# A change to a kernel

A Trainium2 kernel in raw Bass. Each change is traced through the code before it is run; then its result is given, and at the end why.

## The inputs

The reference program's inputs, by name, type and shape:

~~~text
x: float32 [16, 256, 512]
ctx_1024: float32 [16, 256, 512]
L0_attn_W_Q: float32 [16, 512, 64]
L0_attn_b_Q: float32 [16, 64]
L0_attn_W_K: float32 [16, 512, 64]
L0_attn_b_K: float32 [16, 64]
L0_attn_W_V: float32 [16, 512, 64]
L0_attn_b_V: float32 [16, 64]
L0_attn_W_O: float32 [16, 64, 512]
L0_attn_b_O: float32 [512]
L0_xattn_Wq: float32 [512, 512]
L0_xattn_Wk: float32 [512, 512]
L0_xattn_Wv: float32 [512, 512]
L0_xattn_Wo: float32 [512, 512]
L0_ffn_gate_w: float32 [32, 512]
L0_ffn_gate_b: float32 [32]
L0_ffn_w1: float32 [32, 513, 2048]
L0_ffn_w2: float32 [32, 2049, 512]
L1_attn_Wq: float32 [512, 512]
L1_attn_bq: float32 [512]
L1_attn_Wk: float32 [512, 512]
L1_attn_bk: float32 [512]
L1_attn_Wv: float32 [512, 512]
L1_attn_bv: float32 [512]
L1_xattn_Wq: float32 [512, 512]
L1_xattn_bq: float32 [512]
L1_xattn_Wk: float32 [512, 512]
L1_xattn_bk: float32 [512]
L1_xattn_Wv: float32 [512, 512]
L1_xattn_bv: float32 [512]
L1_xattn_Wo: float32 [512, 512]
L1_xattn_bo: float32 [512]
L1_ffn_weight: float32 [512, 512]
L1_ffn_bias: float32 [512]
~~~

## The kernel

This version passes the check below. Parts that the changes do not touch are left out, as marked.

~~~python
from contextlib import ExitStack
import numpy as np
import concourse.bass as bass
from concourse import mybir
F32 = mybir.dt.float32
F32R = mybir.dt.float32r
BF16 = mybir.dt.bfloat16
F16 = mybir.dt.float16
FP8 = mybir.dt.float8e4
ALU = mybir.AluOpType
ACT = mybir.ActivationFunctionType
AX = mybir.AxisListType
P = 128
D = 512
KD = D // P
S = 256
T = S // P
H = 16
EPS = 1e-5
ROPE_BASE = 10000.0
class Phase:
    def __init__(self, nc, name, used):
        self.nc, self.name, self.ctx, self.sems, self.used = nc, name, ExitStack(), [], used
# ... lines 24 to 36 left out
    def sb(self, name, shape, dt=F32):
        return self.ctx.enter_context(self.nc.sbuf_tensor(f"{self.name}_{name}", shape, dt))
    def bank(self, name, dt=F32):
        return self.ctx.enter_context(self.nc.psum_tensor(f"{self.name}_{name}", [P, 2048 // (2 if dt == BF16 else 4)], dt))
    def sem(self, name):
        self.sems.append(self.nc.alloc_semaphore(name=f"{self.name}_{name}"))
        return self.sems[-1]
# ... lines 44 to 48 left out
        first, last = i == 0, i == len(pairs) - 1
        pe.matmul(out, ah, bh, start=first, stop=False)
        pe.matmul(out, ah, bl, start=False, stop=False)
        mm = pe.matmul(out, al, bh, start=False, stop=last)
    return mm
def after(eng, sem, n, per, const, off=0):
# ... lines 55 to 78 left out
    split = [(key, off) for key, off, part in steps if part == 0]
# ... lines 80 to 87 left out
        self.n, self.n_batch = len(self.keys), n_batch
# ... lines 89 to 157 left out
class Handover:
    def __init__(self, nc, ctx, x_next, c_next):
        self.x_next, self.c_next = x_next, c_next
# ... lines 161 to 167 stand in the diff
        self.mv = ctx.enter_context(nc.sbuf_tensor("late_mv", [P, n_batch, T, 2], F32))
        self.gb = ctx.enter_context(nc.sbuf_tensor("late_gb", [P, 1], F32))
        self.rstd = ctx.enter_context(nc.sbuf_tensor("late_rstd", [P, n_batch, T], F32))
        self.half_of = ctx.enter_context(nc.sbuf_tensor("late_half_of", [P, n_batch * T], F32))
        self.x_in, self.x_in_late, self.x_made, self.x_stored, self.gate_in, self.half_ok, self.var_ok, self.pow_ok, self.normed = (
            nc.alloc_semaphore(name=f"late_{n}") for n in (
                "x_in x_in_late x_made x_stored gate_in half_ok var_ok pow_ok normed").split())
    def for_norm(self, nc, E):
        part = [h.rearrange("p n t d -> p (n t d)") for h in self.halves]
        self.w_raw = part[0][:, 0:3 * KD * D].rearrange("p (i k d) -> p i k d", i=3, k=KD)
        self.x_ld = self.halves[0][:, 6, :, :]
        self.b2 = self.halves[0][0:T * E, 7, 0, :]
# ... lines 180 to 192 stand in the diff
        return self.halves[n // half][:, n % half, :, :]
    def add_eps(self, dve, lo, hi):
        dve.tensor_scalar(self.rstd[:, lo:hi, :], self.mv[:, lo:hi, :, 1], EPS, None, ALU.add).then_inc(self.var_ok, 1)
    def powers(self, pool, lo, hi):
        rows = self.rstd[:, lo:hi, :].rearrange("p n t -> p (n t)")
        pool.tensor_tensor(rows, rows, self.half_of[:, lo * T:hi * T], ALU.pow).then_inc(self.pow_ok, 1)
    def normalise(self, dve, n):
        x = self.x_of(n)
        for t in range(T):
# ... lines 202 to 208 stand in the diff
    G = 4
# ... lines 210 to 221 left out
    n_qt = 2 if rotary else 4
    QW = 2 * S if rotary else S
# ... lines 224 to 231 left out
    if rotary:
        PIECES = [("Q", 0, None), ("K", 0, None), ("V", 0, None), ("Q", 1, None), ("K", 1, None),
# ... lines 234 to 236 left out
    else:
        PIECES = [(w, 0, None) for w in "QKVO"]
        EARLY = 4
    LAST_IN = {stage: max(i for i, s in enumerate(STAGES) if s == stage) for stage in STAGES} if rotary else {}
    def user(kinds, last=False):
# ... lines 242 to 245 left out
    with Phase(nc, name, used) as ph:
        A = [ph.bank(f"A{i}") for i in range(2)]
        SC = [ph.bank(f"S{i}") for i in range(4)]
        TP = ph.bank("T")
# ... lines 250 to 256 stand in the diff
        rstd = ph.sb("rstd", [P, T])
        wait_slot = ph.sb("wait_slot", [P, 1])
        if not rotary:
# ... lines 260 to 262 left out
            row_stats, row_kept = ph.sem("row_stats"), ph.sem("row_kept")
# ... lines 264 to 270 stand in the diff
        rsum = ph.sb("rsum", [P, H, T])
# ... lines 272 to 285 left out
        else:
            c_t = over.spare.rearrange("p a b s -> p (a b) s")
            cT = [ph.sb(f"cT{i}", [P, KD, S], F32R) for i in "hl"]
            w_stage = over.halves[1].rearrange("p n t d -> p (n t d)").rearrange("p (i k n) -> p i k n", i=4, k=KD)
# ... lines 290 to 298 left out
        w_in = [ph.sem(f"w_in{i}") for i in range(len(PIECES))]
        w_hi = [ph.sem(f"w_hi{i}") for i in range(len(PIECES))]
        w_lo = [ph.sem(f"w_lo{i}") for i in range(len(PIECES))]
        (x_ok, c_ok, c_hi, c_lo, res_in, res_b, stored, ln, ln_pow, a_full, a_hi, rot_mul, rot_ok, scaled, s_full,
         masked, max_ok, exp_ok, rsum_ok, norm_ok, t_full, pt_dve, pt_act, pv_ok, pool_const, z_hi, z_ok) = (
            ph.sem(n) for n in (
# ... lines 305 to 310 stand in the diff
            w, c, half = PIECES[i]
            ks = slice(0, KD) if half is None else slice(2 * half, 2 * half + 2)
            if rotary:
                room = {"V": V.rearrange("p t n -> p (t n)"), "prob": prob.rearrange("p i s -> p (i s)"),
                        "QK_T": QK_T.rearrange("p j i s -> p (j i s)"), "res": res.rearrange("p t d -> p (t d)"),
# ... lines 316 to 322 stand in the diff
            parts, src = {"Q": (wqs, wq), "K": (wks, wk), "V": (wvs, wv)}[w]
            cols = slice(c * 512, (c + 1) * 512)
            return [v[:, ks, cols] for v in parts], src.rearrange("(k p) n -> p k n", p=P)[:, ks, cols], stage
        def staged(eng, n, first, stage):
            if isinstance(n, int) and n == 0 and first:
# ... lines 328 to 330 left out
        def _(sp):
            def load_piece(i):
                _, src, stage = piece(i)
                if rotary and STAGES[i] in STAGES[:i]:
                    sp.wait_ge(w_lo[max(j for j in range(i) if STAGES[j] == STAGES[i])], 1)
                sp.dma_start(stage, src).then_inc(w_in[i], 16)
# ... lines 337 to 345 stand in the diff
                sp.sem_inc(c_ok, 16)
            load_piece(2)
            if rotary:
                sp.dma_start(bq_c[:, :], bq).then_inc(early_in, 16)
                sp.dma_start(bk_c[:, :], bk).then_inc(early_in, 16)
# ... lines 351 to 356 left out
            if bv is not None:
                sp.dma_start(bv_c[:, :], bv).then_inc(const_in, 16)
            if bo is not None:
# ... lines 360 to 366 stand in the diff
                    if not rotary:
                        sp.wait_ge(c_lo, 2 * r + 2)
                        sp.dma_start(c_t[:, :, :], ctxT[r + 1]).then_inc(c_ok, 16)
# ... lines 370 to 372 left out
                    sp.dma_start(x_out[r - 1].rearrange("(t p) d -> p t d", p=P), over.x_of(r - 1)).then_inc(over.x_stored, 16)
# ... lines 374 to 380 stand in the diff
                    for i in range(EARLY, len(PIECES)):
                        load_piece(i)
# ... lines 383 to 399 left out
        def _(pool):
            def rstds(n):
                pool.wait_ge(ln, 7 * n + 5)
# ... lines 403 to 410 stand in the diff
                to = (QT, KT)[which][:, g % n_qt, :]
                pool.wait_ge(rot_mul, n * 2 * NG + 2 * g + which + 1)
                pool.tensor_tensor(to, to, turned.rearrange("p a s -> p (a s)"), ALU.add).then_inc(rot_ok, 1)
# ... lines 414 to 425 left out
            def body(r):
# ... lines 427 to 438 left out
                if not rotary and isinstance(r, int) and r == n_batch:
                    pool.wait_ge(over.half_ok, 1)
                    for i, (lo, hi) in enumerate(((0, 4), (4, n_batch - 1))):
                        pool.wait_ge(over.var_ok, 1)
# ... lines 443 to 448 stand in the diff
            pe.wait_ge(ident_in, 16)
# ... lines 450 to 689 left out
        def _(dve):
# ... lines 691 to 697 left out
            def norm_stats(n):
                dve.wait_ge(x_ok, 16 * n + 16)
                for t in range(T):
                    dve.bn_stats(stats[:, t, :], x_t[:, t, :]).then_inc(ln, 1)
                dve.wait_ge(ln, 7 * n + 2)
                dve.memset(wait_slot[:, :], 0.0)
                for t in range(T):
                    dve.bn_aggr(mv[:, t, :], stats[:, t, :]).then_inc(ln, 1)
                dve.wait_ge(ln, 7 * n + 4)
                dve.tensor_scalar(rstd[:, :], mv[:, :, 1], EPS, None, ALU.add).then_inc(ln, 1)
            def apply_norm(n):
                dve.wait_ge(ln_pow, n + 1)
                for t in range(T):
                    dve.tensor_scalar(x_t[:, t, :], x_t[:, t, :], mv[:, t, 0:1], rstd[:, t:t + 1], ALU.subtract, ALU.mult).then_inc(ln, 1)
# ... lines 712 to 809 left out
            def heads_lo(n, v):
                dve.wait_ge(z_hi, n * NV + v + 1)
                if bv is None:
                    dve.tensor_tensor(zTs[1][:, v, :], Z[:, 0:S], zTs[0][:, v, :], ALU.subtract).then_inc(z_ok, 1)
# ... lines 814 to 823 stand in the diff
                    if n is None or (key[0] in ("stats", "apply") and is_before(r)):
# ... lines 825 to 834 left out
                        keys(key, n)
# ... lines 836 to 841 stand in the diff
                    elif key[0] == "max":
# ... lines 843 to 886 left out
def expert_phase(nc, used, n_batch, over, consts, gate_w, w1, w2, sel_d, out_d, ctxT, wk, bk, wv, keys_d, values_d, x_d, norm_w):
    E = gate_w.shape[1]
    HID = w1.shape[2]
    Q = HID // 512
    G = P // E
    NG = n_batch // G
    K8 = 8
# ... lines 894 to 900 stand in the diff
        kv_w = [[ph.sb(f"{n}{i}", [P, KD, D], F32R) for i in "hl"] for n in ("wk", "wv")]
# ... lines 902 to 1122 left out
        with Phase(nc, "experts", used) as r:
            HP = [r.bank(f"H{i}") for i in range(2)]
            TP = [r.bank(f"T{i}") for i in range(2)]
            OP = [r.bank(f"O{i}") for i in range(2)]
            KV = [r.bank(f"KV{i}") for i in range(2)]
            v_sb = r.sb("v_sb", [P, KD, T, P])
            cT = [r.sb(f"cT{i}", [P, KD, S], F32R) for i in "hl"]
            k_sb = over.x_t.rearrange("p t d -> p (t d)").rearrange("p (k s) -> p k s", k=KD)
            hid = r.sb("hid", [P, 2, 512])
# ... lines 1132 to 1138 stand in the diff
                r.sem(n) for n in ("tok_ok", "h_full", "act_ok", "ht_full", "ht_ok", "o_full", "o_ok", "f_full", "f_ok"))
            block = r.block()
            @block.sync
            def _(sp):
                with sp.Fori(1, E // 2) as i:
# ... lines 1144 to 1151 left out
                sp.wait_ge(h_full, 2 + E)
                sp.dma_start(over.x_ld, x_d[0].rearrange("(t p) d -> p t d", p=P)).then_inc(over.norm_in, 16)
                sp.wait_ge(sel_stored, 16 * NG)
# ... lines 1155 to 1162 stand in the diff
                pe.sem_inc(o_full, 2)
                pe.sem_inc(ht_full, 2)
                pe.sem_inc(kv_full, 1)
                pe.sem_inc(f_full, 1)
# ... lines 1167 to 1228 left out
            def _(act):
                act.sem_inc(act_ok, 2)
# ... lines 1231 to 1237 stand in the diff
                        act.activation(cT[0][:, 2 * j:2 * j + 2, :], c_t[:, 2 * j:2 * j + 2, :], ACT.Copy).then_inc(c_hi, 1)
                    for s in range(2):
                        e = 2 * i + s
                        act.wait_ge(h_full, 2 + e + 1)
                        act.wait_ge(ht_full, e + 1)
# ... lines 1243 to 1255 stand in the diff
            @block.vector
            def _(dve):
                for count in (ht_ok, f_ok):
                    dve.sem_inc(count, 2)
                dve.sem_inc(kv_ok, 2)
# ... lines 1261 to 1280 left out
                def expert(i, s, last):
# ... lines 1282 to 1286 left out
                    if not last:
                        dve.wait_ge(h_full, e + 2)
                        tokens(e + 1, 1 - s)
# ... lines 1290 to 1295 stand in the diff
                    dve.wait_ge(f_full, e + 1)
                    dve.tensor_copy(o_sb[:, :], OP[s][:, :]).then_inc(o_ok, 1)
                    if s == 0:
# ... lines 1299 to 1305 stand in the diff
                        expert(i, s, False)
                for s in range(2):
                    expert(E // 2 - 1, s, s == 1)
def norm_attention_phase(nc, used, n_batch, over, x_in, x_out, consts, sel_d, out_d, w2, wq, bq, wk, bk, wv, bv, weight, w8_d, keys_d, values_d, last_wq, last_wo):
    E = out_d.shape[1]
    HID = w2.shape[1] - 1
# ... lines 1312 to 1314 left out
    with Phase(nc, "norm", used) as ph:
        A = [ph.bank(f"A{i}") for i in range(2)]
# ... lines 1317 to 1327 stand in the diff
        mv = ph.sb("mv", [P, T, 2])
        rstd = ph.sb("rstd", [P, T])
        minus_half = ph.sb("minus_half", [P, T])
# ... lines 1331 to 1335 left out
        w_b = ph.sb("linear_b", [P, KD, D], BF16)
# ... lines 1337 to 1343 left out
        names = ("const_in w_hi w_lo f_in ob_ok sc_full ln ln_pow xT_full hi_ok lo_ok p_full c_ok "
                 "sq_ok prod_ok rn_ok kv_full fin pool_const linear_in linear_ok linear_stored "
                 "ones_in ones_ok scaled_ok total_ok total_hi total_lo")
        (const_in, w_hi, w_lo, f_in, ob_ok, sc_full, ln, ln_pow, xT_full, hi_ok, lo_ok, p_full, c_ok,
# ... lines 1348 to 1356 stand in the diff
            def load_outputs(n):
                for t in range(T):
                    sp.dma_start(ob[t * E:(t + 1) * E, :], out_d[n]).then_inc(f_in, 16)
            def load(n):
                sp.dma_start(x_ld[:, :, :], x_in[n].rearrange("(t p) d -> p t d", p=P)).then_inc(f_in, 16)
# ... lines 1362 to 1372 stand in the diff
            def body(n, i, s, last):
                if not isinstance(n, int) or n + 2 < n_batch:
                    sp.wait_ge(ln, NL * n + NL + 2)
                    load(n + 2)
                if isinstance(n, int) and n == n_batch - 2:
                    sp.wait_ge(stored[0], 32)
                    sp.dma_start(over.x_t[:, :, :], x_out[0].rearrange("(t p) d -> p t d", p=P)).then_inc(last_x_in, 16)
                    sp.wait_ge(w_lo, 3)
                    for i, (src, here) in enumerate(((last_wq, last_wq_in), (last_wo, last_rest_in))):
                        sp.dma_start(over.last_raw[:, i, :, :], src.rearrange("(k p) n -> p k n", p=P)).then_inc(here, 16)
# ... lines 1383 to 1397 stand in the diff
            pool.memset(ones[:, :], 1.0).then_inc(ones_in, 1)
            pool.wait_ge(pool_const, 1)
            def rstds(n):
                pool.wait_ge(ln, NL * n + 7)
                pool.tensor_tensor(rstd[:, :], rstd[:, :], minus_half[:, :], ALU.pow).then_inc(ln_pow, 1)
            rstds(0)
            def body(n, i, s, last):
                def product(t):
                    pool.wait_ge(c_ok, 3 + NU * n + 2 * t + 2)
                    pool.tensor_tensor(prod[:, t, :], t_sb["k"][:, t, :], t_sb["v"][:, t, :], ALU.mult).then_inc(prod_ok, 1)
                def inverse_norms(j):
# ... lines 1409 to 1420 stand in the diff
        @block.tensor
# ... lines 1422 to 1430 stand in the diff
                for j in range(2):
# ... lines 1432 to 1459 left out
        def _(act):
# ... lines 1461 to 1471 left out
            def body(n, i, s, last):
                for j, (which, t, u) in enumerate((("k", 0, 0), ("k", 1, 2), ("q", 0, 4), ("q", 1, 5))):
# ... lines 1474 to 1480 left out
                    if j == 2:
                        act.wait_ge(total_ok, n + 1)
# ... lines 1483 to 1489 stand in the diff
        @block.vector
        def _(dve):
# ... lines 1492 to 1501 stand in the diff
                for t in range(T):
                    dve.tensor_tensor(x3[:, s, t, :], A[t][:, :], x_ld[:, t, :], ALU.add).then_inc(ln, 1)
                dve.wait_ge(ln, NL * n + 2)
                for t in range(T):
                    dve.bn_stats(stats[:, t, :], x3[:, s, t, :]).then_inc(ln, 1)
# ... lines 1507 to 1512 left out
            def apply_norm(n, s):
                dve.wait_ge(ln_pow, n + 1)
                for t in range(T):
                    dve.tensor_scalar(xn[:, t, :], x3[:, s, t, :], mv[:, t, 0:1], rstd[:, t:t + 1], ALU.subtract, ALU.mult).then_inc(ln, 1)
# ... lines 1517 to 1533 left out
            def quantise(step):
                if step == 0:
                    dve.wait_ge(linear_in, 16)
                    ins = dve.tensor_scalar(small[:, :, :], w_f[:, :, :], 240.0, -240.0, ALU.min, ALU.max)
                else:
                    dve.wait_ge(linear_ok, step)
                if step == 1:
                    ins = dve.tensor_copy(w_8[:, :, :], small[:, :, :], saturate=False)
                if step == 2:
                    ins = dve.tensor_copy(small[:, :, :], w_8[:, :, :])
                if step == 3:
                    ins = dve.tensor_scalar(large[:, :, :], w_f[:, :, :], 448.0, -448.0, ALU.min, ALU.max)
                if step == 4:
                    ins = dve.tensor_scalar(w_8[:, :, :], large[:, :, :], 0.5, None, ALU.mult, saturate=False)
                if step == 5:
                    ins = dve.scalar_tensor_tensor(large[:, :, :], w_8[:, :, :], 2.0, small[:, :, :], ALU.mult, ALU.subtract)
                if step == 6:
                    ins = dve.tensor_tensor(w_f[:, :, :], w_f[:, :, :], w_f[:, :, :], ALU.mult)
                if step == 7:
                    ins = dve.tensor_scalar(w_f[:, :, :], w_f[:, :, :], 256.0, None, ALU.is_ge)
                if step == 8:
                    ins = dve.tensor_tensor(large[:, :, :], large[:, :, :], w_f[:, :, :], ALU.mult)
# ... lines 1556 to 1561 stand in the diff
                    dve.bn_stats(stats[:, t, :], over.x_t[:, t, :]).then_inc(first_stats, 1)
                dve.wait_ge(first_stats, 2)
                dve.memset(wait_slot[:, :], 0.0)
                for t in range(T):
                    dve.bn_aggr(mv[:, t, :], stats[:, t, :]).then_inc(first_stats, 1)
                dve.wait_ge(first_stats, 4)
                dve.tensor_scalar(rstd[:, :], mv[:, :, 1], EPS, None, ALU.add).then_inc(first_stats, 1)
            def first_rows_normalised():
                dve.wait_ge(first_pow, 1)
                for t in range(T):
# ... lines 1572 to 1579 stand in the diff
                        output_bias(n + 1)
                    if u == 2 and not last:
                        residual_and_stats(n + 1, i + s, 1 - s)
                    if u == 3 and not last:
# ... lines 1584 to 1592 stand in the diff
                        dve.wait_ge(prod_ok, 2 * n + 2)
                        dve.wait_ge(scaled_ok, n + 1)
                        dve.scalar_tensor_tensor(prod[:, 1, :], prod[:, 1, :], rn[:, 1:2], prod[:, 0, :], ALU.mult, ALU.add).then_inc(total_ok, 1)
                        dve.wait_ge(total_hi, n + 1)
                        dve.tensor_tensor(total[1][:, :], prod[:, 1, :], total[0][:, :], ALU.subtract).then_inc(total_lo, 1)
# ... lines 1598 to 1607 left out
def last_phase(nc, used, n_batch, over, x_in, x_out, consts, keys_d, values_d, w8_d, wq, wo, bq, bv, bo, bias, order):
# ... lines 1609 to 1625 left out
    with Phase(nc, name, used) as ph:
        A = [ph.bank(f"A{i}") for i in range(2)]
# ... lines 1628 to 1630 left out
        ident, x_t, res_ld, w_stage, wqs = over.ident, over.x_t, over.last_res, over.last_raw, over.last_wq
# ... lines 1632 to 1635 left out
        stats = ph.sb("stats", [P, 2, T, 6])
        mv = ph.sb("mv", [P, 2, T, 2])
        rstd = ph.sb("rstd", [P, 2, T])
        wait_slot = ph.sb("wait_slot", [P, 5])
        minus_half = ph.sb("minus_half", [P, T])
# ... lines 1641 to 1644 left out
        sums = ph.sb("sums", [P, H, T])
# ... lines 1646 to 1661 left out
        w_in = ph.sem("w_in")
        a_free = [ph.sem(f"a_free{i}") for i in range(2)]
        (b_in, r_in, w8_in, w_hi, w_lo, x_ok, res_in, res_b, stored, ln, ln_pow, a_full, x_hi, scaled, s_full,
         max_ok, exp_ok, rsum_ok, norm_ok, t_full, pt_dve, pt_act, pv_ok, pool_const, with_eps, with_eps_l, z_hi, z_ok, fl, fl_pow, biased,
         fin) = (
            ph.sem(n) for n in (
# ... lines 1668 to 1673 stand in the diff
        @block.sync
        def _(sp):
            def load_keys(n, g):
                sp.dma_start(KT[:, g, :], keys_d[n, :, g, :]).then_inc(keys_in[g], 16)
            def load_values(n, g):
# ... lines 1679 to 1690 stand in the diff
            def body(r):
# ... lines 1692 to 1715 left out
        def _(pool):
            def rstds(n):
                pool.wait_ge(ln, NL * n + 4)
                pool.tensor_tensor(rstd[:, 0, :], mv[:, 0, :, 1], eps[:, :], ALU.add).then_inc(with_eps, 1)
                pool.wait_ge(with_eps, n + 1)
                pool.tensor_tensor(rstd[:, 0, :], rstd[:, 0, :], minus_half[:, :], ALU.pow).then_inc(ln_pow, 1)
# ... lines 1722 to 1959 left out
            def norm_stats(n):
                dve.wait_ge(x_ok, 16 * n + 16)
                for t in range(T):
                    dve.bn_stats(stats[:, 0, t, :], x_t[:, t, :]).then_inc(ln, 1)
                dve.wait_ge(ln, NL * n + 2)
                dve.memset(wait_slot[:, 0:1], 0.0)
                for t in range(T):
                    dve.bn_aggr(mv[:, 0, t, :], stats[:, 0, t, :]).then_inc(ln, 1)
            def apply_norm(n):
                dve.wait_ge(ln_pow, n + 1)
                for t in range(T):
                    dve.tensor_scalar(x_t[:, t, :], x_t[:, t, :], mv[:, 0, t, 0:1], rstd[:, 0, t:t + 1], ALU.subtract, ALU.mult).then_inc(ln, 1)
# ... lines 1972 to 2065 left out
    first = angles[:, :half].T
# ... lines 2067 to 2081 left out
    n_batch = np.asarray(inputs["ctx_1024"]).shape[0]
# ... lines 2083 to 2096 left out
def decoder(nc, a, c, out, n_batch):
    def scratch(name, shape):
        return nc.dram_tensor(name, shape, F32, kind="Internal").ap()
    x1, x2, x4 = (scratch(f"x{i}", (n_batch, S, D)) for i in (1, 2, 4))
    front = ExitStack()
    used = []
# ... lines 2103 to 2109 stand in the diff
                        32, True, "cross0", over, gate=(a["L0_ffn_gate_w"], a["L0_ffn_gate_b"]), ctxT=a["ctx_1024"])
    E, HID = a["L0_ffn_w1"].shape[0], a["L0_ffn_w1"].shape[2]
    sel_d = scratch("sel", (n_batch, E, S))
    out_d = scratch("experts_out", (n_batch, E, D))
    keys_d = scratch("keys", (n_batch, P, KD, S))
    values_d = scratch("values", (n_batch, P + 1, KD, T, P))
    w8_d = nc.dram_tensor("linear", (P, KD * D), BF16, kind="Internal").ap()
# ... lines 2117 to 2124 left out
    def last(x, y):
# ... lines 2126 to 2148 left out
    n_batch = a["x"].shape[0]
# ... lines 2150 to 2153 left out
~~~

## The check

Each version is built for the chip and then run in the instruction-level simulator with its race detector on. The run must end, and the outputs must be finite and agree with the reference within bounds. A version can fail by a data race, a semaphore race, a deadlock, NaN or inf, wrong values, a read of memory that it has not written, or a refusal by the build. The simulator fills memory that was never written with NaN and refuses most reads of bytes that still belong to an earlier tile.

## Change 1, to the kernel above

~~~diff
--- before.py
+++ after.py
@@ -161,7 +161,10 @@
         self.ident = ctx.enter_context(nc.sbuf_tensor("front_ident", [P, P], F32))
         self.x_t = ctx.enter_context(nc.sbuf_tensor("front_x_t", [P, T, D], F32))
         self.spare = ctx.enter_context(nc.sbuf_tensor("front_spare", [P, 2, 2, S], F32))
-        self.ident_in, self.x_first, self.c_first = (nc.alloc_semaphore(name=f"front_{n}") for n in ("ident_in", "x_first", "c_first"))
+        self.shared = ctx.enter_context(nc.sbuf_tensor("front_shared", [P, 2 * T * D], F32))
+        self.ident_in, self.x_first, self.c_first, self.wq_first, self.first_stats, self.first_pow, self.self_stored = (
+            nc.alloc_semaphore(name=f"front_{n}") for n in (
+                "ident_in", "x_first", "c_first", "wq_first", "first_stats", "first_pow", "self_stored"))
     def for_route(self, nc, ctx, n_batch, E):
         self.halves = [ctx.enter_context(nc.sbuf_tensor(f"late_x{i}", [P, n_batch // 2, T, D], F32)) for i in range(2)]
         self.gateT = ctx.enter_context(nc.sbuf_tensor("late_gateT", [P, KD, E], F32))
@@ -180,13 +183,19 @@
         self.sel2 = self.halves[0][0:T * E, 7, 1, 0:P]
         self.linear = [part[1][:, i * KD * D:(i + 1) * KD * D].rearrange("p (k d) -> p k d", k=KD) for i in range(3)]
         self.w_raw_in = [nc.alloc_semaphore(name=f"late_w_raw_in{i}") for i in range(3)]
-        self.norm_in = nc.alloc_semaphore(name="late_norm_in")
+        self.ob_first = self.x_t[0:T * E, 0, :]
+        self.o_last = self.spare.rearrange("p a b s -> p (a b s)")[0:32, 0:D]
+        self.sel_last = self.halves[0][0:1, 7, 1, P:P + S]
+        self.norm_in, self.out_stored, self.ob_zero = (
+            nc.alloc_semaphore(name=f"late_{n}") for n in ("norm_in", "out_stored", "ob_zero"))
     def for_last(self, nc, ctx):
         part = [h.rearrange("p n t d -> p (n t d)") for h in self.halves]
         self.last_raw = part[0][:, 0:2 * KD * D].rearrange("p (i k d) -> p i k d", i=2, k=KD)
         self.last_res = self.halves[0][:, 4, :, :]
         self.last_keys = part[1][:, 6 * T * D:7 * T * D].rearrange("p (g s) -> p g s", s=S)
         self.last_values = part[1][:, 7 * T * D:8 * T * D].rearrange("p (g t c) -> p g t c", t=T, c=P)
+        self.norm_stored = [nc.alloc_semaphore(name=f"late_norm_stored{i}") for i in range(2)]
+        self.last_rest_in = nc.alloc_semaphore(name="late_last_rest_in")
         self.last_wq = [ctx.enter_context(nc.sbuf_tensor(f"late_wq{i}", [P, KD, D], F32R)) for i in "hl"]
     def x_of(self, n):
         half = self.halves[0].shape[1]
@@ -202,7 +211,7 @@
             ins = dve.tensor_scalar(x[:, t, :], x[:, t, :], self.mv[:, n, t, 0:1], self.rstd[:, n, t:t + 1], ALU.subtract, ALU.mult)
         ins.then_inc(self.normed, 1)
 def attention_phase(nc, name, used, n_batch, x_in, x_out, consts, wq, wk, wv, wo, d_head, causal, order,
-                    over, gate=None, ctxT=None, bq=None, bk=None, bv=None, bo=None, rope=None):
+                    over, wq_next=None, gate=None, ctxT=None, bq=None, bk=None, bv=None, bo=None, rope=None):
     rotary = rope is not None
     HD = H * d_head
     CH = HD // 512
@@ -250,7 +259,7 @@
         Z = ph.bank("Z")
         ident, x_t, ident_in = over.ident, over.x_t, over.ident_in
         if not rotary:
-            ph.sems += [over.ident_in, over.x_first, over.c_first]
+            ph.sems += [over.ident_in, over.x_first, over.c_first, over.wq_first, over.first_stats, over.first_pow, over.self_stored]
         res = ph.sb("res", [P, T, D])
         stats = ph.sb("stats", [P, T, 6])
         mv = ph.sb("mv", [P, T, 2])
@@ -264,7 +273,7 @@
         minus_half = ph.sb("minus_half", [P, T])
         xT = [ph.sb(f"xT{i}", [P, KD, S], F32R) for i in "hl"]
         V = ph.sb("V", [P, T, HD])
-        QK_T = ph.sb("QK_T", [P, 2, n_qt, QW])
+        QK_T = over.shared.rearrange("p (j i s) -> p j i s", j=2, i=n_qt)
         QT, KT = QK_T[:, 0, :, :], QK_T[:, 1, :, :]
         neg_max = ph.sb("neg_max", [P, H, T])
         sums = ph.sb("sums", [P, H, T])
@@ -305,6 +314,8 @@
                 "x_ok c_ok c_hi c_lo res_in res_b stored ln ln_pow a_full a_hi rot_mul rot_ok scaled s_full "
                 "masked max_ok exp_ok rsum_ok norm_ok t_full pt_dve pt_act pv_ok pool_const z_hi z_ok").split())
         a_free = [ph.sem(f"a_free{i}") for i in range(2)]
+        if rotary:
+            stored = over.self_stored
         N_EARLY = 4 if rotary else 0
         N_CONST = (1 if causal else 0) + sum(v is not None for v in (bv, bo))
         def piece(i):
@@ -316,7 +327,7 @@
                         "probT": probT.rearrange("p i s -> p (i s)")}[STAGES[i]]
                 stage = room[:, 0:(KD if half is None else 2) * 512].rearrange("p (k n) -> p k n", n=512)
             else:
-                stage = w_stage[:, i, :, :]
+                stage = w_stage[:, i, :, :] if i else over.shared.rearrange("p (k n) -> p k n", k=KD)
             if w == "O":
                 rows = wo.rearrange("(k p) m -> p k m", p=P)[:, 4 * c:4 * c + 4, :]
                 return [v[:, 4 * c:4 * c + 4, :][:, ks, :] for v in wos], rows[:, ks, :], stage
@@ -337,9 +348,11 @@
             if rotary:
                 sp.dma_start(x_t[:, :, :], x_in[0].rearrange("(t p) d -> p t d", p=P)).then_inc(x_ok, 16)
                 sp.dma_start(ident[:, :], consts["ident"]).then_inc(ident_in, 16)
-            load_piece(0)
+                load_piece(0)
             load_piece(1)
             if not rotary:
+                sp.wait_ge(over.wq_first, 16)
+                sp.sem_inc(w_in[0], 16)
                 sp.wait_ge(over.x_first, 16)
                 sp.sem_inc(x_ok, 16)
                 sp.wait_ge(over.c_first, 16)
@@ -360,7 +373,12 @@
                 sp.dma_start(bo_r[:, :], bo.partition_broadcast(P)).then_inc(const_in, 16)
             for i in range(5 if rotary else 3, EARLY):
                 load_piece(i)
+            if not rotary:
+                sp.wait_ge(over.self_stored, 16 * n_batch)
             def body(r):
+                if rotary and isinstance(r, int) and r == n_batch:
+                    sp.wait_ge(s_full, n_batch * H)
+                    sp.dma_start(over.shared.rearrange("p (k n) -> p k n", k=KD), wq_next.rearrange("(k p) n -> p k n", p=P)).then_inc(over.wq_first, 16)
                 if not isinstance(r, int) or 0 <= r < n_batch - 1:
                     sp.wait_ge(a_full, uses.at(("X", 1), r) + 1)
                     sp.dma_start(x_t[:, :, :], x_in[r + 1].rearrange("(t p) d -> p t d", p=P)).then_inc(x_ok, 16)
@@ -374,7 +392,8 @@
                 elif not isinstance(r, int) or r > 0:
                     sp.wait_ge(a_free[BANK[o]], freed[BANK[o]].at(o, r - 1) + 1)
                     sp.dma_start(x_out[r - 1].rearrange("(t p) d -> p t d", p=P), res[:, :, :]).then_inc(stored, 16)
-                    sp.wait_ge(stored, r * 16)
+                    if not (rotary and isinstance(r, int) and r == n_batch):
+                        sp.wait_ge(stored, r * 16)
                     if not rotary:
                         sp.wait_ge(row_kept, r * 16)
                 if rotary and isinstance(r, int) and r == 0:
@@ -403,8 +422,10 @@
                 pool.tensor_tensor(rstd[:, :], rstd[:, :], minus_half[:, :], ALU.pow).then_inc(ln_pow, 1)
             pool.memset(minus_half[:, :], -0.5).then_inc(pool_const, 1)
             pool.wait_ge(pool_const, 1)
-            rstds(0)
-            if not rotary:
+            if rotary:
+                rstds(0)
+            else:
+                pool.sem_inc(ln_pow, 1)
                 pool.memset(over.half_of[:, :], -0.5).then_inc(over.half_ok, 1)
             def rotated(key, n):
                 which, g = "QK".index(key[0]), key[1]
@@ -443,6 +464,9 @@
                         over.powers(pool, lo, hi)
                 if rotary and isinstance(r, int) and r == 0:
                     res_bias(0)
+                if rotary and isinstance(r, int) and r == n_batch:
+                    pool.wait_ge(over.first_stats, 5)
+                    pool.tensor_tensor(rstd[:, :], rstd[:, :], minus_half[:, :], ALU.pow).then_inc(over.first_pow, 1)
             over_batches(pool, n_batch, body)
         @block.tensor
         def _(pe):
@@ -814,10 +838,26 @@
                 else:
                     dve.scalar_tensor_tensor(zTs[1][:, v, :], Z[:, 0:S], bv_c[:, v:v + 1], zTs[0][:, v, :],
                                              ALU.add, ALU.subtract).then_inc(z_ok, 1)
-            norm_stats(0)
-            apply_norm(0)
+            def next_stats():
+                dve.wait_ge(over.x_first, 16)
+                for t in range(T):
+                    dve.bn_stats(stats[:, t, :], x_t[:, t, :]).then_inc(over.first_stats, 1)
+                dve.wait_ge(over.first_stats, 2)
+                dve.memset(wait_slot[:, :], 0.0)
+                for t in range(T):
+                    dve.bn_aggr(mv[:, t, :], stats[:, t, :]).then_inc(over.first_stats, 1)
+                dve.wait_ge(over.first_stats, 4)
+                dve.tensor_scalar(rstd[:, :], mv[:, :, 1], EPS, None, ALU.add).then_inc(over.first_stats, 1)
+            def next_normalised():
+                dve.wait_ge(over.first_pow, 1)
+                for t in range(T):
+                    dve.tensor_scalar(x_t[:, t, :], x_t[:, t, :], mv[:, t, 0:1], rstd[:, t:t + 1], ALU.subtract, ALU.mult)
             if rotary:
+                norm_stats(0)
+                apply_norm(0)
                 low_pieces(1)
+            else:
+                dve.sem_inc(ln, 7)
             def body(r):
                 for key, off, _ in DVE_ORDER:
                     n = batch_of(r, off, n_batch)
@@ -836,6 +876,11 @@
                     elif key[0] == "V":
                         values(key, n)
                     elif key[0] == "O":
+                        if rotary and isinstance(r, int) and r == n_batch:
+                            if key[1] == 0:
+                                next_stats()
+                            else:
+                                next_normalised()
                         output(key, n)
                     elif key[0] == "mask":
                         mask(n, key[1])
@@ -894,7 +939,7 @@
     NQ = HID // (P * Q)
     with Phase(nc, "moe", used) as ph:
         ident = over.ident
-        merged = ph.sb("merged", [P, E, KD, n_batch])
+        merged = over.shared.rearrange("p (e k b) -> p e k b", e=E, k=KD)
         w1_s = [ph.sb("w1_0", [P, KD, HID]), over.halves[0].rearrange("p n t d -> p (n t d)").rearrange("p (k j) -> p k j", k=KD)]
         w2_s = [ph.sb("w2_0", [P, Q, NQ, D]), over.halves[1].rearrange("p n t d -> p (n t d)").rearrange("p (n q m) -> p n q m", n=Q, q=NQ)]
         b1_s = [ph.sb(f"b1_{i}", [Q, 512]) for i in range(2)]
@@ -1132,7 +1177,7 @@
             hidT = r.sb("hidT", [P, 2, NQ, P])
             o_sb = r.sb("o_sb", [P, D])
             o_sum = r.sb("o_sum", [32, D])
-            stored = r.sem("stored")
+            stored = over.out_stored
             c_hi, c_lo, kv_full, kv_ok, k_stored, v_stored = (
                 r.sem(n) for n in "c_hi c_lo kv_full kv_ok k_stored v_stored".split())
             tok_ok, h_full, act_ok, ht_full, ht_ok, o_full, o_ok, f_full, f_ok = (
@@ -1155,8 +1200,13 @@
                 for t in range(T):
                     sp.dma_start(over.sel2[t * E:(t + 1) * E, :], sel_d[0][:, t * P:(t + 1) * P]).then_inc(over.norm_in, 16)
                     sp.dma_start(over.b2[t * E:(t + 1) * E, :], w2[:, HID, :]).then_inc(over.norm_in, 16)
+                sp.dma_start(over.sel_last, sel_d[0][E - 1:E, :]).then_inc(over.norm_in, 16)
                 for i, w in enumerate(norm_w):
                     sp.dma_start(over.w_raw[:, i, :, :], w.rearrange("(k p) n -> p k n", p=P)).then_inc(over.w_raw_in[i], 16)
+                sp.wait_ge(over.ob_zero, 1)
+                sp.wait_ge(stored, 16 + 16 * (E - 1))
+                for t in range(T):
+                    sp.dma_start(over.ob_first[t * E:(t + 1) * E - 1, :], out_d[0, 0:E - 1, :]).then_inc(over.norm_in, 16)
             @block.tensor
             def _(pe):
                 pe.sem_inc(h_full, 2)
@@ -1231,7 +1281,8 @@
                 act.sem_inc(stored, 16)
                 act.sem_inc(k_stored, 16)
                 act.sem_inc(v_stored, 16)
-                with act.Fori(0, E // 2) as i:
+                def pair(i, last):
+                    at = slice(i, i + 1) if isinstance(i, int) else bass.ds(i, 1)
                     act.wait_ge(c_in, 16 * i + 16)
                     act.wait_ge(kv_full, 4 * i + 1)
                     for j in range(2):
@@ -1243,13 +1294,15 @@
                         act.activation(hid[:, s, :], HP[s][:, :], ACT.Gelu).then_inc(act_ok, 1)
                         if s == 1:
                             act.wait_ge(kv_ok, 4 * i + 6)
-                            act.dma_start(values_d[bass.ds(i, 1), 0:P].rearrange("o p g t c -> (o p) g t c"), v_sb[:, :, :, :]).then_inc(v_stored, 16)
+                            act.dma_start(values_d[at, 0:P].rearrange("o p g t c -> (o p) g t c"), v_sb[:, :, :, :]).then_inc(v_stored, 16)
                         act.wait_ge(f_ok, 2 + e + 1)
-                        act.dma_start(out_d[:, bass.ds(e, 1), :].rearrange("b o d -> b (o d)"), o_sum[0:n_batch, :]).then_inc(stored, 16)
+                        act.dma_start(out_d[:, bass.ds(e, 1) if not isinstance(e, int) else slice(e, e + 1), :].rearrange("b o d -> b (o d)"), (over.o_last if last and s == 1 else o_sum)[0:n_batch, :]).then_inc(stored, 16)
                         if s == 0:
                             act.wait_ge(kv_ok, 4 * i + 4)
-                            act.dma_start(keys_d[bass.ds(i, 1)].rearrange("o p g s -> (o p) g s"), k_sb[:, :, :]).then_inc(k_stored, 16)
-                act.wait_ge(stored, 16 + 16 * E)
+                            act.dma_start(keys_d[at].rearrange("o p g s -> (o p) g s"), k_sb[:, :, :]).then_inc(k_stored, 16)
+                with act.Fori(0, E // 2 - 1) as i:
+                    pair(i, False)
+                pair(E // 2 - 1, True)
                 act.wait_ge(k_stored, 16 + 16 * n_batch)
                 act.wait_ge(v_stored, 16 + 16 * n_batch)
                 act.wait_ge(sel_stored, 16 * NG)
@@ -1290,6 +1343,9 @@
                     if s == 0:
                         keys_out(i, 0)
                     else:
+                        if last:
+                            dve.wait_ge(k_stored, 16 + 16 * n_batch)
+                            dve.memset(over.ob_first, 0.0).then_inc(over.ob_zero, 1)
                         values_out(i, 0)
                         values_out(i, 1)
                     dve.wait_ge(o_full, 2 + e + 1)
@@ -1299,7 +1355,7 @@
                         keys_out(i, 1)
                     dve.wait_ge(f_full, 1 + e + 1)
                     dve.wait_ge(stored, 16 * e + 16)
-                    dve.tensor_copy(o_sum[:, :], OP[s][0:32, :]).then_inc(f_ok, 1)
+                    dve.tensor_copy(over.o_last if last else o_sum[:, :], OP[s][0:32, :]).then_inc(f_ok, 1)
                 tokens(0, 0)
                 with dve.Fori(0, E // 2 - 1) as i:
                     for s in range(2):
@@ -1317,11 +1373,12 @@
         B = [ph.bank(f"B{i}") for i in range(2)]
         C = [ph.bank(f"C{i}") for i in range(3)]
         KV = ph.bank("KV")
-        ph.sems += [*over.w_raw_in, over.norm_in]
+        ph.sems += [*over.w_raw_in, over.norm_in, over.out_stored, over.ob_zero]
+        N_FIRST = 2 + 3 * T
         ident, w_stage, x_ld, b2, sel2 = over.ident, over.w_raw, over.x_ld, over.b2, over.sel2
         w = {n: [ph.sb(f"w{n}{i}", [P, KD, D], F32R) for i in "hl"] for n in "qkv"}
         bias = {n: ph.sb(f"b{n}", [P, D]) for n in "qkv"}
-        x3 = ph.sb("x3", [P, 2, T, D])
+        x3 = over.shared.rearrange("p (i t d) -> p i t d", i=2, t=T)
         xn = ph.sb("xn", [P, T, D])
         ob = ph.sb("ob", [T * E, D])
         stats = ph.sb("stats", [P, T, 6])
@@ -1348,9 +1405,10 @@
          sq_ok, prod_ok, rn_ok, kv_full, fin, pool_const, linear_in, linear_ok, linear_stored,
          ones_in, ones_ok, scaled_ok, total_ok, total_hi, total_lo) = (ph.sem(n) for n in names.split())
         w_in = over.w_raw_in
-        last_x_in, last_wq_in, last_rest_in, first_stats, first_pow, first_ok, last_hi, last_lo = (
-            ph.sem(n) for n in "last_x_in last_wq_in last_rest_in first_stats first_pow first_ok last_hi last_lo".split())
-        stored = [ph.sem(f"stored{i}") for i in range(2)]
+        last_rest_in = over.last_rest_in
+        last_x_in, last_wq_in, first_stats, first_pow, first_ok, last_hi, last_lo = (
+            ph.sem(n) for n in "last_x_in last_wq_in first_stats first_pow first_ok last_hi last_lo".split())
+        stored = over.norm_stored
         block = ph.block()
         @block.sync
         def _(sp):
@@ -1362,11 +1420,11 @@
                 load_outputs(n)
                 for t in range(T):
                     sp.dma_start(sel2[t * E:(t + 1) * E, :], sel_d[n][:, t * P:(t + 1) * P]).then_inc(f_in, 16)
-            load_outputs(0)
-            sp.wait_ge(over.norm_in, 16 * (1 + 2 * T))
-            sp.sem_inc(f_in, 16 * (1 + T))
+            sp.wait_ge(over.norm_in, 16 * N_FIRST)
+            sp.sem_inc(f_in, 16 * (1 + 2 * T))
             for n, src in zip("kvq", (bk, bv, bq)):
                 sp.dma_start(bias[n][:, :], src.partition_broadcast(P)).then_inc(const_in, 16)
+            sp.wait_ge(over.out_stored, 16 + 16 * E)
             sp.wait_ge(ln, 2)
             load(1)
             sp.dma_start(w_f[:, :, :], weight.rearrange("(k p) m -> p k m", p=P)).then_inc(linear_in, 16)
@@ -1383,15 +1441,13 @@
                     sp.dma_start(over.last_res, x_out[0].rearrange("(t p) d -> p t d", p=P)).then_inc(last_rest_in, 16)
                     sp.dma_start(over.last_keys, keys_d[0]).then_inc(last_rest_in, 16)
                     sp.dma_start(over.last_values, values_d[0, 0:P]).then_inc(last_rest_in, 16)
+                if isinstance(n, int) and n == n_batch - 1:
+                    sp.wait_ge(linear_ok, 10)
+                    sp.dma_start(w8_d, w_b[:, :, :].rearrange("p k m -> p (k m)")).then_inc(linear_stored, 16)
                 sp.wait_ge(fin, 4 * n + 4)
                 sp.dma_start(x_out[n].rearrange("(t p) d -> p t d", p=P), x3[:, s, :, :]).then_inc(stored[s], 16)
             over_pairs(sp, n_batch, body)
-            sp.wait_ge(linear_ok, 10)
-            sp.dma_start(w8_d, w_b[:, :, :].rearrange("p k m -> p (k m)")).then_inc(linear_stored, 16)
-            for s in range(2):
-                sp.wait_ge(stored[s], 16 + 8 * n_batch)
             sp.wait_ge(linear_stored, 16)
-            sp.wait_ge(last_rest_in, 16 * 4)
         @block.gpsimd
         def _(pool):
             pool.memset(minus_half[:, :], -0.5).then_inc(pool_const, 1)
@@ -1409,12 +1465,12 @@
                     pool.wait_ge(sq_ok, 1 + 4 * n + 2 * j + 2)
                     pool.tensor_tensor(rn[:, 2 * j:2 * j + 2], ssq[:, 2 * j:2 * j + 2], minus_half[:, :], ALU.pow).then_inc(rn_ok, 1)
                 product(0)
+                if last:
+                    pool.wait_ge(first_stats, 5)
+                    pool.tensor_tensor(rstd[:, :], rstd[:, :], minus_half[:, :], ALU.pow).then_inc(first_pow, 1)
                 inverse_norms(0)
                 if not last:
                     rstds(n + 1)
-                else:
-                    pool.wait_ge(first_stats, 5)
-                    pool.tensor_tensor(rstd[:, :], rstd[:, :], minus_half[:, :], ALU.pow).then_inc(first_pow, 1)
                 product(1)
                 inverse_norms(1)
             over_pairs(pool, n_batch, body)
@@ -1422,9 +1478,12 @@
         def _(pe):
             def spread(n):
                 pe.wait_ge(ob_ok, n + 1)
-                for t in range(T):
-                    mm = pe.matmul(A[t][:, :], sel2[t * E:(t + 1) * E, :], ob[t * E:(t + 1) * E, :], start=True, stop=True,
+                first = isinstance(n, int) and n == 0
+                for t in range(T):
+                    mm = pe.matmul(A[t][:, :], sel2[t * E:(t + 1) * E, :], ob[t * E:(t + 1) * E, :], start=True, stop=not first,
                                    tile_position=(t * E, 0))
+                    if first:
+                        mm = pe.matmul(A[t][:, :], over.sel_last[:, t * P:(t + 1) * P], over.o_last[0:1, :], start=False, stop=True)
                 mm.then_inc(sc_full, 1)
             def transposes(n):
                 pe.wait_ge(ln, NL * n + NL)
@@ -1483,7 +1542,7 @@
                         act.activation(total[0][:, :], prod[:, 1, :], ACT.Copy).then_inc(total_hi, 1)
                     if j == 2 and not last:
                         take_hi(n + 1, 1 - s)
-                    if j == 1 and last:
+                    if j == 0 and last:
                         act.wait_ge(last_wq_in, 16)
                         act.activation(over.last_wq[0][:, :, :], over.last_raw[:, 0, :, :], ACT.Copy).then_inc(last_hi, 1)
             over_pairs(act, n_batch, body)
@@ -1492,10 +1551,13 @@
             dve.sem_inc(c_ok, 3)
             for s in range(2):
                 dve.sem_inc(stored[s], 16)
-            dve.wait_ge(over.norm_in, 16 * (1 + 2 * T))
+            dve.wait_ge(over.norm_in, 16 * N_FIRST)
             def output_bias(n):
-                dve.wait_ge(f_in, 16 * (1 + 2 * T) * (n + 1))
-                dve.tensor_tensor(ob[:, :], ob[:, :], b2[:, :], ALU.add).then_inc(ob_ok, 1)
+                if isinstance(n, int) and n == 0:
+                    dve.tensor_tensor(ob[:, :], over.ob_first, b2[:, :], ALU.add).then_inc(ob_ok, 1)
+                else:
+                    dve.wait_ge(f_in, 16 * (1 + 2 * T) * (n + 1))
+                    dve.tensor_tensor(ob[:, :], ob[:, :], b2[:, :], ALU.add).then_inc(ob_ok, 1)
             def residual_and_stats(n, i, s):
                 dve.wait_ge(sc_full, n + 1)
                 dve.wait_ge(stored[s], 16 + 16 * i)
@@ -1556,6 +1618,8 @@
                 if step == 9:
                     ins = dve.tensor_tensor(w_b[:, :, :], large[:, :, :], small[:, :, :], ALU.add)
                 ins.then_inc(linear_ok, 1)
+            for step in range(4):
+                quantise(step)
             def first_rows_stats():
                 dve.wait_ge(last_x_in, 16)
                 for t in range(T):
@@ -1572,8 +1636,8 @@
                     dve.tensor_scalar(over.x_t[:, t, :], over.x_t[:, t, :], mv[:, t, 0:1], rstd[:, t:t + 1], ALU.subtract, ALU.mult).then_inc(first_ok, 1)
             def body(n, i, s, last):
                 for u, (which, t) in enumerate(ORDER):
-                    if isinstance(n, int) and u < 5:
-                        quantise(u + 5 * s)
+                    if isinstance(n, int) and u < (2 if last else 4):
+                        quantise(4 + u + 4 * s)
                     dve.wait_ge(p_full, NU * n + u + 1)
                     dve.tensor_tensor(t_sb[which][:, t, :], C[u % 3][:, :], bias[which][:, :], ALU.add).then_inc(c_ok, 1)
                     if u == 1 and not last:
@@ -1584,9 +1648,9 @@
                         apply_norm(n + 1, 1 - s)
                     if u == 1 and last:
                         first_rows_stats()
+                    if u == 2 and last:
+                        first_rows_normalised()
                     if u == 3 and last:
-                        first_rows_normalised()
-                    if u == 5 and last:
                         dve.wait_ge(last_hi, 1)
                         dve.tensor_tensor(over.last_wq[1][:, :, :], over.last_raw[:, 0, :, :], over.last_wq[0][:, :, :], ALU.subtract).then_inc(last_lo, 1)
                     if u == 4:
@@ -1668,6 +1732,7 @@
                 "b_in r_in w8_in w_hi w_lo x_ok res_in res_b stored ln ln_pow a_full x_hi scaled s_full "
                 "max_ok exp_ok rsum_ok norm_ok t_full pt_dve pt_act pv_ok pool_const with_eps with_eps_l z_hi z_ok fl fl_pow biased "
                 "fin").split())
+        ph.sems += [*over.norm_stored, over.last_rest_in]
         block = ph.block()
         def rows(a):
             return a.rearrange("(t p) d -> p t d", p=P)
@@ -1679,12 +1744,15 @@
                 sp.dma_start(V[:, g, :, :], values_d[n, 0:P, g, :, :]).then_inc(values_in[g], 16)
             sp.dma_start(bq_c[:, :], bq).then_inc(b_in, 16)
             sp.dma_start(bv_c[:, :], bv).then_inc(b_in, 16)
+            sp.wait_ge(over.last_rest_in, 16 * 4)
             for count in (w_in, x_ok, *keys_in, *values_in, res_in, stored):
                 sp.sem_inc(count, 16)
             sp.dma_start(bo_r[:, :], bo.partition_broadcast(P)).then_inc(r_in, 16)
             sp.dma_start(bias_r[:, :], bias.partition_broadcast(P)).then_inc(r_in, 16)
             sp.dma_start(w8[:, :, :].rearrange("p k n -> p (k n)"), w8_d).then_inc(w8_in, 16)
             sp.dma_start(ident_b[:, :], consts["ident_b"]).then_inc(w8_in, 16)
+            for s in range(2):
+                sp.wait_ge(over.norm_stored[s], 16 + 8 * n_batch)
             def has_next(n):
                 return not isinstance(n, int) or n + 1 < n_batch
             steps = [(key, off) for key, off, _ in PE_ORDER]
@@ -2103,7 +2171,7 @@
     over = Handover(nc, front, x1[0].rearrange("(t p) d -> p t d", p=P), a["ctx_1024"][0])
     def self0(x, y):
         attention_phase(nc, "self0", used, n_batch, x, y, c, a["L0_attn_W_Q"], a["L0_attn_W_K"], a["L0_attn_W_V"], a["L0_attn_W_O"],
-                        64, True, "self", over, bq=a["L0_attn_b_Q"], bk=a["L0_attn_b_K"], bv=a["L0_attn_b_V"], bo=a["L0_attn_b_O"],
+                        64, True, "self", over, wq_next=a["L0_xattn_Wq"], bq=a["L0_attn_b_Q"], bk=a["L0_attn_b_K"], bv=a["L0_attn_b_V"], bo=a["L0_attn_b_O"],
                         rope=(c["cosT"], c["sinT"]))
     def cross0(x, y):
         attention_phase(nc, "cross0", used, n_batch, x, y, c, a["L0_xattn_Wq"], a["L0_xattn_Wk"], a["L0_xattn_Wv"], a["L0_xattn_Wo"],
~~~

### Trace

1. Hunks in order.
 - `Handover`: new `front_shared` [P, 2048] F32, plus semaphores `wq_first`, `first_stats`, `first_pow`, `self_stored`.
 - `for_norm`: views `ob_first` (in `x_t`), `o_last` (in `spare`) and `sel_last` (in `halves[0]`), plus `out_stored` and `ob_zero`. `for_last`: `norm_stored` and `last_rest_in`.
 - `attention_phase`: `QK_T` moves into `shared`. Cross piece 0 is staged there by the self phase. The first normalisation of cross moves to the end of self, and the final store wait moves to cross.
 - Experts: `merged` moves into `shared`, the last pair is peeled, the last output goes to `o_last`, and 31 rows of `out_d[0]` are prefetched.
 - Norm: `x3` moves into `shared`, the bias and spread of batch 0 change, quantise steps and first-row work move earlier, and end waits move to `last_phase`.

2. Shapes in `shared`. Rotary `QK_T` is 2·2·512 = 2048 and cross is 2·4·256 = 2048. `merged` with E = 32, KD = 4, n_batch = 16 is 2048. `x3` is 2·2·512 = 2048. The wq stage is 4·512 = 2048. Every view fits. Four phases swap a private 8 KiB buffer for the shared one; `last_phase` gains 8 KiB, and its total cannot be formed from the printed lines.

3. Can the wq load overwrite live `QK_T`? SP issues it at `r == n_batch` after `sp.wait_ge(s_full, n_batch * H)`. If `s_full` counts heads, 256 means every score matmul has finished reading Q and K. Nothing printed makes scores depend on SP's later work in that trip, since the store of `x_out[r - 1]` follows them. The increments of `s_full` are left out.

4. Cross `QK_T` lands on the staged wq. Q results depend on both parts of wq. A K result could come earlier, but its matmul needs the split of piece 1, which follows piece 0 if one engine splits in order. Those lines are left out, and nothing printed contradicts that order. `w_in[0]` gets 16 after `wq_first`, so the split reads loaded bytes.

5. Early normalisation. `next_stats` makes 2 + 2 + 1 = 5 increments of `first_stats`. Pool waits for 5 and raises `first_pow`; DVE waits for 1 before writing `x_t`. Cross replaces seven `ln` increments with `sem_inc(ln, 7)` and one `ln_pow`, matching `7 * n + ...` for n = 1. Is `x_first` loaded before DVE reaches ("O", 0) of the last trip? Its issue line is left out, so a cycle through the last store can be neither shown nor excluded.

6. The last self store is in flight when the phase ends, with `res` as its source. Cross waits `over.self_stored` at 16·16 = 256 before `body`, the exact total. Which cross buffer takes those bytes, and whether an earlier line writes them, is left out. Cross piece 1 goes to `halves[1]`; `res` was the first allocation of the self phase, which makes an overlap with that later buffer unlikely.

7. Experts, `stored`. ACT adds 16, then one DMA per expert. SP waits 16 + 16·31 = 512. Could the last DMA's partial increments fill that count? The Trainium skill warns that two DMAs in flight on one semaphore can do so. DVE waits `16 * e + 16` = 512 at e = 31 before the copy that raises `f_ok`, and the last DMA follows `f_ok`. All 31 earlier DMAs have landed by then.

8. `ob_first` covers `k_sb` bytes. DVE waits `k_stored` at 16 + 256 before the memset. ACT issues the keys of i = 15 in its s = 0 half, after `f_ok` of e = 30 and `kv_ok` 64, both raised before DVE's s = 1 wait, so there is no cycle. SP waits `ob_zero` before its DMA. The prefetch reads rows 0..30 while the last store writes row 31, which is disjoint.

9. `o_last` shares `spare` with the context. At e = 31 the context of i = 15 has gone through `c_hi` and the K and V products, and `values_out(i, 1)` precedes the copy. The `c_lo` line is left out, but the low part must precede those products. The last store reads `o_last`, which outlives the phase; `o_sum` was last read by e = 30, complete at 512.

10. `norm_in`: x 1, sel2 2, b2 2, `sel_last` 1, `ob_first` 2 = 8 = `2 + 3 * T`. `f_in` receives 80, so batch 1 waits 160 correctly. `load(1)` follows `out_stored` at 16 + 512 = 528, the full total, and `ln` 2, which implies the spread has read `ob` and `sel2`.

11. Spread of batch 0: row 31 of each half holds zero plus b2; a K = 1 matmul adds `sel_last` times `o_last[0:1, :]` with `start=False`. The sum is right. For t = 1 the first matmul uses row tile 32 and the second starts at partition 0, both into `A[1]`. The Trainium skill says different row tiles of one tiling mode writing one bank can collide. Both are PE instructions issued in order, and the second has no `tile_position`. This is a real hazard, but whether the check reports it is not shown.

12. Quantise: 4 upfront, 4..7 at n = 14, and 8 and 9 at n = 15, which totals ten. `quantise(0)` waits `linear_in`, loaded after `sp.wait_ge(ln, 2)`. That requires `residual_and_stats(0)` to be issued earlier on DVE. The call is not printed; the gap before `def quantise` has room for it. If it came later, this would deadlock.

13. The last trip. SP waits `linear_ok` 10, reached at u = 1, before `fin`. Pool's first-row power now follows `product(0)`, which needs u = 0 and 1; `first_rows_stats` runs at u = 1 and `first_rows_normalised` waits at u = 2, so there is no cycle. `last_hi` at j = 0 needs wq loaded at n = 14.

14. Moved waits: `norm_stored` reaches 16 + 8·16 = 144 and is awaited in `last_phase`; its source `x3` persists. `last_rest_in` is 64 from four DMAs, awaited before SP signals `w_in`, `res_in` and the keys. `linear_stored` is still awaited in norm.

15. Every printed count balances and no printed line shows a certain fault. The riskiest new access is the last expert's store left in flight; `o_last` in `spare` and the wait for 528 close it. Residual risks are the row tiles of `A[1]`, the place of `quantise(0)` and the issue point of `x_first`. The forecast is a pass, with a deadlock or bank conflict the likeliest alternatives.

Verdict before the run: it passes the check (chance of passing: 60 in 100).

### Result

The version failed with a data race.

~~~text
PsumBankConflict: PSUM bank conflict (core 0): PE WRITE(norm_A1) and the earlier PE WRITE(norm_A1) both use PSUM bank 1, partitions 0-31, and nothing orders them: the earlier instruction is PE instruction #13979 and engine PE is only synchronized with PE instructions through #13976. PSUM collision: two Tensor Engine matmuls from different row tiles (stationary operands at SBUF partitions 32 and 0, tiling mode 32x128) write the same PSUM bank quadrant (partitions 0-127 and 0-127) without ordering. The PE array runs different row tiles of one tiling mode concurrently; on trn2 this is NRT error 1004 (PSUM_COLLISION) at 4 or more fp32 columns per matmul and silently wrong sums at 1-2 columns.
Prior Instruction I-7518 :  PE Matmult out=[dt.float32@norm_A1_set:[[512, 128], [1, 512]]] in=[dt.float32@norm_ob_set+16384:[[512, 32], [1, 512]], dt.float32@late_x0_set+269824:[[8192, 32], [1, 128]]] start_tensor_calc=True stop_tensor_calc=False tile_size=(32, 128) tile_position=(32, 0) 
Current Instruction I-7519 :  PE Matmult out=[dt.float32@norm_A1_set:[[512, 128], [1, 512]]] in=[dt.float32@front_spare_set:[[1024, 1], [1, 512]], dt.float32@late_x0_set+7936:[[8192, 1], [1, 128]]] start_tensor_calc=False stop_tensor_calc=True tile_size=(32, 128) tile_position=(0, 0)  update:S[norm_sc_full]++1
~~~

## Trying a fix

Step 11 found this hazard. I-7518 is the K = 32 matmul for t = 1 from row tile 32, and I-7519 is the K = 1 matmul from row tile 0; both write norm_A1. PE is synchronized only through #13976, before #13979, so a completion wait must separate them.

~~~diff
--- before.py
+++ after.py
@@ -1410,4 +1410,5 @@
             ph.sem(n) for n in "last_x_in last_wq_in first_stats first_pow first_ok last_hi last_lo".split())
         stored = over.norm_stored
+        spread_ok = ph.sem("spread_ok")
         block = ph.block()
         @block.sync
@@ -1483,5 +1484,8 @@
                     mm = pe.matmul(A[t][:, :], sel2[t * E:(t + 1) * E, :], ob[t * E:(t + 1) * E, :], start=True, stop=not first,
                                    tile_position=(t * E, 0))
-                    if first:
+                if first:
+                    mm.then_inc(spread_ok, 1)
+                    pe.wait_ge(spread_ok, 1)
+                    for t in range(T):
                         mm = pe.matmul(A[t][:, :], over.sel_last[:, t * P:(t + 1) * P], over.o_last[0:1, :], start=False, stop=True)
                 mm.then_inc(sc_full, 1)
~~~

The second K = 32 matmul raises `spread_ok` on completion, and PE waits for 1 before either K = 1 matmul. These two share row tile 0 and use different banks. `sc_full` still rises once, after the last write. The patch adds one semaphore and no buffer; norm had already given up three of its own. The remaining risk is a later fault hidden by this stop, in the norm tail or in `last_phase`. Chance of passing: 80 in 100.

The patched version passed the check.

The run confirms that the wait on `spread_ok` closes the reported race; the patched version was not run on a chip. It cures the fault and keeps the change. It gives up one harmless overlap: the K = 1 write to `A[0]`, in the same row tile as the write before it, waits too. "a completion wait must separate them" is too strong, since K = 1 operands starting at partition 32 would share row tile 32 for `A[1]`.

## Why change 1 failed

The rule comes from the message and from the Trainium skill's PSUM page: different row tiles of one tiling mode must not write one bank quadrant at the same time, and PE issue order does not prevent the overlap. In the earlier passing kernel `spread` wrote each bank with one matmul, so each row tile had its own bank.

A chip would be harmed: the skill reports an error for writes as wide as these, 512 fp32 columns each.

The trace in hindsight. Step 11 found the exact pair and called it a real hazard, then left it open: "Both are PE instructions issued in order" and "whether the check reports it is not shown". The check's failure list includes a data race, which is how it reports two unordered writes like these to one bank quadrant, and issue order on PE is no ordering between row tiles of one tiling mode. It is true that the second matmul has no `tile_position`, but its row position can be read: the Trainium skill ties that to the operands' start partition, and both operands of the second matmul start at 0. That it runs in the 32x128 mode is confirmed by the message.

Step 15's "no printed line shows a certain fault" is therefore weak ground for a pass: the pair stands in the printed `spread`, where nothing closes it. The step kept the row tiles of `A[1]` only as a residual risk and chose the last store, closed by 528, as the riskiest access instead.

The deadlocks left open at `quantise(0)` and at the issue point of `x_first` are not faults: the patched version leaves those lines alone, and it passed.

To carry over. When a change makes two matmuls write the same quadrant of one bank, accumulating or not, compare the start partitions of the two stationary operands. If they lie in different row tiles of one tiling mode, look for a semaphore wait that proves the earlier write complete, or an explicit drain, between the two writes, since PE issue order does not separate them; otherwise give both the same row tile, or give each row tile its own bank.
